# A change to a kernel

A Trainium2 kernel in raw Bass. Each change is traced through the code before it is run; then its result is given, and at the end why.

## The inputs

The reference program's inputs, by name, type and shape:

~~~text
x: float32 [8, 64, 1024]
ctx_2048: float32 [8, 1601, 1024]
mask_BxSx4224_bf0: bool [8, 64, 2112]
L0_xattn_wq: float32 [1024, 1024]
L0_xattn_wk: float32 [1024, 1024]
L0_xattn_wv: float32 [1024, 1024]
L0_xattn_wo: float32 [1024, 1024]
L0_attn_w_qkv: float32 [3072, 1024]
L0_attn_w_out: float32 [1024, 1024]
L0_ffn_Wg: float32 [8, 1024, 1024]
L0_ffn_Wu: float32 [8, 1024, 1024]
L0_ffn_Wd: float32 [8, 1024, 1024]
L0_ffn_Wr: float32 [1024, 8]
L0_ffn_temperature: float32 [1]
~~~

## The kernel

This version passes the check below. Parts that the changes do not touch are left out, as marked.

~~~python
import concourse.bass as bass
from concourse import mybir
from contextlib import ExitStack
F32 = mybir.dt.float32
F32R = mybir.dt.float32r
BF16 = mybir.dt.bfloat16
I32 = mybir.dt.int32
ALU = mybir.AluOpType
ACT = mybir.ActivationFunctionType
AX = mybir.AxisListType
P = 128
B, QL, D, KV = 8, 64, 1024, 1601
C = D // P
TOK = B * QL
TT = TOK // P
H, DH = 16, 64
NE, F = 8, 1024
HALF = 512
UNIT = 2048
RING = 4
AHEAD = RING - 1
KFULL = 3 * HALF
KREM = KV - KFULL
KTAIL = KREM + 1
KEYS = KV + QL
NCH = 14
EPS = 1e-5
U_Q, U_K, U_V = 0, 4, 8
U_KEYS0 = 12
PER_BATCH = 14
U_WO = U_KEYS0 + B * PER_BATCH
U_QKV = U_WO + 4
U_WOUT = U_QKV + 12
U_FFN = U_WOUT + 4
PER_EXPERT = 12
W_FFN = U_FFN - B * PER_BATCH
O_LN1 = 0
O_QK = O_LN1 + 8
O_V = O_QK + 16
O_WO = O_V + 8
O_LN2 = O_WO + 8
O_QKV = O_LN2 + 8
O_WOUT = O_QKV + 24
O_LN3 = O_WOUT + 8
O_FFN = O_LN3 + 8
CAP = 256
NT = CAP // P
ITEMS = 2 * NE
assert NT * P == CAP and 2 * CAP == TOK
ROPE = 3 * DH
LIST = 5
ROUTE = CAP + NE + NE * NE + 3 * TT
SCALE = 1.0 / 32.0
HEAD_SCALE = 0.125
CENTER = 0.36787944117144233
LOWER = 0.21231792754821915
UPPER = 0.5
def released():
    silent, table = 0, []
    def unit(sem, value):
        nonlocal silent
        if sem is None:
            silent += 1
            sem, value = "unit_used", silent
        table.append((sem, value))
    def projection(base, groups):
        for g in range(groups):
            unit(None, 0)
            unit("out_ready", base + 4 * (g + 1))
# ... lines 70 to 89 left out
class Steps:
    def __init__(self, engine, sem):
        self.engine, self.sem, self.n, self.k, self.i, self.per = engine, sem, 0, 0, 0, 0
    def done(self, ins):
        ins.then_inc(self.sem, 1)
        self.k += 1
    def wait(self):
        self.engine.wait_ge(self.sem, self.n + self.k + self.per * self.i)
    def loop(self, i, per):
        self.n, self.k, self.i, self.per = self.n + self.k, 0, i, per
    def end(self, turns):
        assert self.k == self.per, (self.k, self.per)
        self.n, self.k, self.i, self.per = self.n + self.per * turns, 0, 0, 0
def perceiver_block(nc, x_d, ctx_d, keys_d, tail_d, w_d, wr_d, temp_d, ident_d, rope_d, route_d, count_d, out_d):
    with ExitStack() as ctx:
        def sb(name, shape, dt=F32):
            return ctx.enter_context(nc.sbuf_tensor(name, shape, dt))
        def sem(name):
            return ctx.enter_context(nc.semaphore(name))
        new_k_d = nc.dram_tensor("new_keys_t", (P, C, TOK), F32).ap()
        x_mid_d = nc.dram_tensor("x_mid", (P, TT * D), F32).ap()
        new_v_d = nc.dram_tensor("new_values", (TOK, D), F32).ap()
        x_norm_d = nc.dram_tensor("x_norm", (TOK, D), F32).ap()
        ps = ctx.enter_context(nc.psum_tensor("ps", [P, 8, HALF], F32))
        raw = sb("raw", [P, RING, UNIT])
        hi = sb("hi", [P, RING, UNIT], F32R)
        lo = sb("lo", [P, RING, UNIT], F32R)
# ... lines 117 to 123 left out
        eps = sb("eps", [P, 1])
# ... lines 125 to 128 left out
        small = sb("small", [P, 15, TT * NE])
# ... lines 130 to 144 left out
        lo_done = sem("lo_done")
# ... lines 146 to 179 left out
        hpt_ready = sem("hpt_ready")
        hpt_evac = sem("hpt_evac")
        ho_ready = sem("ho_ready")
        ho_hi = sem("ho_hi")
        ho_split = sem("ho_split")
        wr_hi_done = sem("wr_hi_done")
        wr_split = sem("wr_split")
        logits_ready = sem("logits_ready")
        logits_out = sem("logits_out")
        logits_turned = sem("logits_turned")
        z_ready = sem("z_ready")
        ez_ready = sem("ez_ready")
        dist_ready = sem("dist_ready")
        edist_ready = sem("edist_ready")
        silu_done = sem("silu_done")
        rope_loaded = sem("rope_loaded")
        route_loaded = sem("route_loaded")
        count_loaded = sem("count_loaded")
        member_ready = sem("member_ready")
        rank_ready = sem("rank_ready")
        counts_ready = sem("counts_ready")
        routed = sem("routed")
        x_norm_stored = sem("x_norm_stored")
        sel_built = sem("sel_built")
        list_summed = sem("list_summed")
        list_ready = sem("list_ready")
        target_ready = sem("target_ready")
        gathered = [sem(f"gathered{n}") for n in range(NT)]
        rows_turned = sem("rows_turned")
        xg_hi = sem("xg_hi")
        xg_done = sem("xg_done")
        gu_ready = sem("gu_ready")
        h_split = sem("h_split")
        y_ready = sem("y_ready")
        y_done = sem("y_done")
        scattered = sem("scattered")
        pool_passed = sem("pool_passed")
        meta_ready = sem("meta_ready")
        with ExitStack() as phase:
            def pb(name, shape, dt=F32):
                return phase.enter_context(nc.sbuf_tensor(name, shape, dt))
            qs = pb("qs", [P, 2, C, P], F32R)
            pt = pb("pt", [P, NCH, P], F32R)
            S = pb("scores", [P, 2, KEYS])
            lorow = pb("lorow", [QL, 2, HALF])
            olo = pb("olo", [QL, D])
            O = pb("attended", [QL, D])
# ... lines 227 to 230 left out
            wr_raw = pb("wr_raw", [P, C, NE])
            temp = small[:, 14, 31:32]
        with ExitStack() as phase:
            qk = pb("qk", [P, TT, 2 * D])
            sc = pb("head_scores", [P, 2, D])
            qkt = pb("qkt", [P, 2 * C, P])
            pth = pb("pth", [P, H, QL])
            heads = pb("heads", [P, 3, H])
            rope_c = pb("rope_c", [P, ROPE])
            cos_t, sin_t, mask_t = (rope_c[:, j * DH:(j + 1) * DH] for j in range(3))
            hmx, hsum, hinv = (heads[:, j, :] for j in range(3))
            rope_a, rope_b = sc[:, 0, :].rearrange("p (s n) -> p s n", s=2), sc[:, 1, :].rearrange("p (s n) -> p s n", s=2)
            xn2 = sc[:, :, :]
        with ExitStack() as phase:
            with ExitStack() as early:
                def eb(name, shape, dt=F32):
                    return early.enter_context(nc.sbuf_tensor(name, shape, dt))
                rows = eb("rows", [P, NT, D])
                y = eb("y", [P, NT, D])
                sel = eb("sel", [P, TT, CAP], BF16)
                token_w = eb("token_w", [P, TT, ITEMS, LIST], BF16)
                item_list = eb("item_list", [P, TT, LIST], BF16)
                listed = eb("listed", [P, NT, LIST])
                slot_token = eb("slot_token", [P, NT])
                slot_w = eb("slot_w", [P, NT])
                source = eb("source", [P, NT], I32)
                target = eb("target", [P, 2, NT], I32)
                target_w = eb("target_w", [P, NT])
            pb("qk_space", [P, TT, 2 * D])
            h_hi = pb("h_hi", [P, C, CAP], F32R)
            h_lo = pb("h_lo", [P, C, CAP], F32R)
            count_c = pb("count_c", [P, 2 * P])
            earlier, ones = count_c[:, 0:P], count_c[:, P:2 * P]
            route_c = pb("route_c", [P, ROUTE])
            places = route_c[:, 0:CAP]
            expert_ids = route_c[:, CAP:CAP + NE]
            earlier_expert = route_c[:, CAP + NE:CAP + NE + NE * NE]
            token_id, token_p, token_t = (route_c[:, CAP + NE + NE * NE + j * TT:CAP + NE + NE * NE + (j + 1) * TT]
                                          for j in range(3))
        logits_t = xq[0:NE, TT * D:TT * D + TOK]
        silu = xq[:, TT * D:TT * D + 2 * CAP].rearrange("p (s n) -> p s n", s=2)
        xg = act_hi
        def xn_rows(n, t):
            if n == 2 and t >= 2:
                return qkt[:, :, :].rearrange("p (s c) n -> p s (c n)", s=2)[:, t - 2, :]
            return (xn1 if n == 0 else xn2)[:, t % 2, :]
        v = x
        free = released()
        release = {"gu_ready": gu_ready, "y_ready": y_ready, "out_ready": out_ready, "unit_used": unit_used,
                   "s_ready": s_ready, "o_ready": o_ready}
        assert len(free) == U_FFN + NE * PER_EXPERT
        block = ctx.enter_context(nc.Block())
        @block.sync
        def _(sp):
            def load(k, src, per=0, i=0, dst=None):
                if k >= RING:
                    sp.wait_ge(lo_done, k - RING + 1 + per * i)
                sp.dma_start(raw[:, k % RING, :] if dst is None else dst, src).then_inc(landed[k % RING], 16)
            def load_keys(k, b, per=0, i=0, first=False):
                for u in range(6):
                    load(k + u, keys_d[b, u], per, i)
                view = raw[:, (k + 6) % RING, 0:C * (KTAIL + QL)].rearrange("p (c n) -> p c n", c=C)
                load(k + 6, tail_d[b], per, i, view[:, :, 0:KTAIL])
                if first:
                    for s in range(2):
                        sp.wait_ge(kv_stored[s], 16 * 8)
                sp.dma_start(view[:, :, KTAIL:], new_k_d[:, :, bass.ds(b * QL, QL)]).then_inc(new_landed, 16)
            def load_values(k, b, per=0, i=0):
                for u in range(6):
                    load(k + u, ctx_d[b, 2 * P * u:2 * P * (u + 1), :].rearrange("(j p) d -> p j d", p=P), per, i,
                         raw[:, (k + u) % RING, :].rearrange("p (j d) -> p j d", j=2))
                load(k + 6, ctx_d[b, KFULL:KV, :], per, i, raw[0:KREM, (k + 6) % RING, 0:D])
                sp.dma_start(raw[0:QL, (k + 6) % RING, D:2 * D],
                             new_v_d[bass.ds(b * QL, QL), :]).then_inc(new_landed, 16)
# ... lines 305 to 336 left out
        def _(pool):
# ... lines 338 to 358 left out
            for t in range(TT):
                pool.wait_ge(xn_ready, 2 * TT + t + 1)
                pool.dma_start(x_norm_d[t * P:(t + 1) * P, :], xn_rows(2, t)).then_inc(x_norm_stored, 16)
            pool.dma_start(out_d.rearrange("(t p) d -> p t d", p=P), x[:, :, :]).then_inc(scattered, 16)
            def gather(e):
                pool.wait_ge(list_ready, e + 1)
                pool.sem_inc(pool_passed, 1)
                pool.wait_ge(x_norm_stored, 16 * TT)
                for n in range(NT):
                    pool.indirect_dma_start(rows[:, n, :], None, x_norm_d,
                                            bass.IndirectOffsetOnAxis(ap=source[:, n:n + 1], axis=0))\
                        .then_inc(gathered[n], 16)
            def scatter(e):
                for g in range(2):
                    for n in range(NT):
                        pool.wait_ge(y_done, 4 * e + (2 * g + n + 2))
                        pool.sem_inc(pool_passed, 1)
                        pool.wait_ge(scattered, 16)
                        pool.indirect_dma_start(out_d.rearrange("t (g d) -> (t g) d", g=2),
                                                bass.IndirectOffsetOnAxis(ap=target[:, g, n:n + 1], axis=0),
                                                y[:, n, g * HALF:(g + 1) * HALF], None, compute_op=ALU.add)\
                            .then_inc(scattered, 16)
            gather(0)
            for e in range(NE):
                if e + 1 < NE:
                    gather(e + 1)
                scatter(e)
            pool.wait_ge(scattered, 64 * NE + 16)
            pool.wait_ge(meta_ready, 1)
            more = pool.value_load(meta[0:1, 0:1], min_val=0, max_val=NE)
            with pool.If(more > 0):
                with pool.Fori(0, more) as j:
                    gather(j + NE)
                    scatter(j + NE)
                    pool.wait_ge(scattered, 64 * j + (64 * (NE + 1) + 16))
        TURN_BANK = 2
        LIST_BANK = 5
        Y_BANK = (6, 2)
        LN_BANK = (4, 0, 4)
        KEY_LAST, VALUE_LAST = "keys", "values"
        def part(buf, k, kind):
            if kind == KEY_LAST:
                return buf[:, k % RING, 0:C * (KTAIL + QL)]
            if kind == VALUE_LAST:
                return buf[0:KREM, k % RING, :]
            return buf[:, k % RING, :]
        def kind_of(pos):
            return {6: KEY_LAST, 13: VALUE_LAST}.get(pos % PER_BATCH)
        @block.scalar
        def _(act):
            def split(k, per=0, i=0, kind=None, used=None):
                act.wait_ge(landed[k % RING], 16 * (per // RING) * i + 16 * (k // RING + 1))
                if kind:
                    b2 = (k - U_KEYS0 - 6) // 7
                    act.wait_ge(new_landed, 16 * (b2 + 1) + 16 * (per // 7) * i)
                if used:
                    act.wait_ge(*used)
                elif k >= RING:
                    name, value = free[k - RING + per]
                    grows = free[k - RING + 2 * per][1] - value
                    act.wait_ge(release[name], grows * i + (value - grows) if per else value)
                act.activation(part(hi, k, kind), part(raw, k, kind), ACT.Copy).then_inc(hi_done, 1)
            def norm(n, base, after=lambda t: None):
                for t in range(TT):
                    act.wait_ge(stats_ready, TT * n + t + 1)
                    act.activation(std[:, t:t + 1], mv[:, t, 1:2], ACT.Sqrt, bias=eps[:, 0:1]).then_inc(std_ready, 1)
                for j in range(2 * TT):
                    t, h = j // 2, j % 2
                    act.wait_ge(out_ready, base + j + 1)
                    act.activation(act_hi[:, 4 * h:4 * h + 4, t * P:(t + 1) * P],
                                   ps[:, LN_BANK[n] + j % 4, :].rearrange("p (c n) -> p c n", c=4),
                                   ACT.Copy).then_inc(ln_hi, 1)
                    if h:
                        after(t)
            def first_units(t):
                if t > 0:
                    split(t - 1)
            act.wait_ge(eps_set, 1)
            norm(0, O_LN1, first_units)
            act.wait_ge(router_loaded, 16)
            act.activation(wr_hi[:, :, :], wr_raw[:, :, :], ACT.Copy).then_inc(wr_hi_done, 1)
            for k in range(U_Q, U_KEYS0):
                split(k + AHEAD)
            def q_hi(s, b, i=0):
                if s >= 2:
                    act.wait_ge(s_ready, 4 * (s - 1) + 8 * i)
                act.activation(qs[:, s % 2, :, 0:QL], q[:, b, :, :], ACT.Copy).then_inc(q_hi_done, 1)
            def score_rows(s, j, i=0):
                n = 4 * s + j
                w = HALF if j < 3 else KTAIL + QL
                act.wait_ge(s_ready, n + 1 + 8 * i)
                if n >= 2:
                    act.wait_ge(s_evac, n - 1 + 8 * i)
                act.activation(lorow[:, j % 2, 0:w], ps[QL:P, j, 0:w], ACT.Copy).then_inc(lorow_ready, 1)
            def exps(s, i=0):
                act.wait_ge(negmax_ready, s + 1 + 2 * i)
                act.activation(S[0:QL, s % 2, :], S[0:QL, s % 2, :], ACT.Exp, bias=nb[:, s % 2:s % 2 + 1], scale=SCALE,
                               accum_out=sums[:, s % 2:s % 2 + 1]).then_inc(p_ready, 1)
            def ot_hi(s, b, i=0):
                act.wait_ge(ot_ready, s + 1 + 2 * i)
                act.activation(act_hi[:, :, bass.ds(b * QL, QL)], ps[:, 6, :].rearrange("p (c n) -> p c n", c=C),
                               ACT.Copy).then_inc(ot_hi_done, 1)
            def step(s, i=0, loop=False, nxt=True):
                per = 2 * PER_BATCH if loop else 0
                k0 = U_KEYS0 + 7 + PER_BATCH * s
                for pos in range(0 if nxt else 7, PER_BATCH):
# ... lines 465 to 475 left out
                    if pos == (4 if nxt else 7):
                        if not nxt:
                            ot_hi(s - 1, s - 1)
                        for h, (a, e) in enumerate(((0, 8), (8, NCH))):
                            act.wait_ge(pt_ready, 2 * s + h + 1 + 4 * i)
                            act.activation(pt[:, a:e, 0:QL],
                                           ps[:, 4 + h, 0:(e - a) * QL].rearrange("p (k n) -> p k n", n=QL),
                                           ACT.Copy).then_inc(pt_hi_done, 1)
                    if pos == 10 and nxt:
                        exps(s + 1, i)
                    if pos == 8 and nxt:
                        q_hi(s + 2, 2 * i + (s + 2), i)
                    if pos == 13:
                        act.wait_ge(o_ready, s + 1 + 2 * i)
                        act.activation(olo[:, :], ps[QL:P, 6:8, :].rearrange("p a n -> p (a n)"),
                                       ACT.Copy).then_inc(olo_ready, 1)
                if not nxt:
                    split(k + AHEAD)
# ... lines 494 to 502 left out
            with act.Fori(0, 3) as i:
                step(1, i, True)
                step(2, i, True)
            step(7, nxt=False)
            ot_hi(7, 7)
            for k in range(U_WO, U_QKV):
# ... lines 509 to 513 left out
            def heads_t(t):
                for w in range(2):
                    act.wait_ge(tq_ready, 2 * t + w + 1)
                    act.activation(qkt[:, C * w:C * (w + 1), :].rearrange("p c n -> p (c n)"),
                                   ps[:, 2 * w:2 * w + 2, :].rearrange("p a n -> p (a n)"),
                                   ACT.Copy).then_inc(tq_evac, 1)
            def heads_exp(t):
                act.wait_ge(hs_shifted, t + 1)
                act.activation(sc[:, t % 2, :], sc[:, t % 2, :], ACT.Exp).then_inc(hs_exp, 1)
            act.activation(small[:, 14, 30:31], eps[:, :], ACT.Exp)
            heads_t(0)
            heads_t(1)
            heads_exp(0)
            for t in range(TT):
                act.wait_ge(hpt_ready, t + 1)
                for a in range(2):
                    for b in range(2):
                        heads_a = pth[b * QL:(b + 1) * QL, :, :].rearrange("p (m a) n -> p m a n", a=2)[:, :, a, :]
                        act.activation(heads_a, ps[a * QL:(a + 1) * QL, 0:2, :].rearrange("p k (j n) -> p (k j) n", n=P)
                                       [:, :, b * QL:(b + 1) * QL], ACT.Copy).then_inc(hpt_evac, 1)
                if t + 1 < TT:
                    heads_exp(t + 1)
                act.wait_ge(ho_ready, t + 1)
                act.activation(act_hi[:, :, t * P:(t + 1) * P].rearrange("p c (b n) -> p b c n", b=2),
                               ps[:, 6:8, :].rearrange("p b (c n) -> p b c n", c=C), ACT.Copy).then_inc(ho_hi, 1)
                if t + 2 < TT:
                    heads_t(t + 2)
            for k in range(U_WOUT, U_FFN):
                split(k + AHEAD)
            norm(2, O_LN3)
            act.activation(small[:, 14, 29:30], eps[:, :], ACT.Exp).then_inc(y_done, 1)
            act.wait_ge(logits_ready, 1)
            act.activation(logits_t, ps[0:NE, 0, 0:TOK], ACT.Copy).then_inc(logits_out, 1)
            act.wait_ge(z_ready, 1)
            act.activation(small[:, 1, :], small[:, 0, :], ACT.Exp, scale=-1.0).then_inc(ez_ready, 1)
            act.wait_ge(dist_ready, 1)
            act.activation(small[:, 5, :], small[:, 4, :], ACT.Exp, scale=-1.0 / 0.1).then_inc(edist_ready, 1)
            act.activation(small[:, 6, :], small[:, 4, :], ACT.Exp, scale=-1.0 / 0.3).then_inc(edist_ready, 1)
            def turned_hi(e):
                for b in range(4):
                    act.wait_ge(rows_turned, 4 * e + (b + 1))
                    act.activation(xg[:, 2 * b:2 * b + 2, 0:CAP],
                                   ps[:, TURN_BANK + b, :].rearrange("p (c n) -> p c n", c=2),
                                   ACT.Copy).then_inc(xg_hi, 1)
            def item(e, u0, first, more):
                if first:
                    for k in range(AHEAD):
                        split(u0 + k, PER_EXPERT, e)
                    turned_hi(e)
                for k in range(PER_EXPERT):
                    if more or k + AHEAD < PER_EXPERT:
                        split(u0 + k + AHEAD, PER_EXPERT, e, used=(gu_ready, 8 * e + 1) if k == 0 else None)
                    if k < 8:
                        act.wait_ge(gu_ready, 8 * e + (k + 1))
                        act.activation(silu[:, k % 2, :], ps[:, k % 2, 0:CAP], ACT.Silu).then_inc(silu_done, 1)
                    if k == 7 and more:
                        turned_hi(e + 1)
                    if k in (9, 11):
                        g = (k - 9) // 2
                        act.wait_ge(target_ready, e + 1)
                        for n in range(NT):
                            act.wait_ge(y_ready, 4 * e + (2 * g + n + 1))
                            act.activation(y[:, n, g * HALF:(g + 1) * HALF], ps[:, Y_BANK[g] + n, :], ACT.Copy,
                                           scale=target_w[:, n:n + 1]).then_inc(y_done, 1)
            turned_hi(0)
            with act.Fori(0, NE - 1) as e:
                item(e, U_FFN, False, True)
            item(NE - 1, U_FFN, False, False)
            act.wait_ge(meta_ready, 1)
            more = act.value_load(meta[0:1, 0:1], min_val=0, max_val=NE)
            with act.If(more > 0):
                with act.Fori(0, more) as j:
                    item(j + NE, U_FFN, True, False)
        @block.vector
        def _(dve):
            steps = Steps(dve, dve_step)
            def split(k, per=0, i=0, kind=None):
                dve.wait_ge(hi_done, k + 1 + per * i)
                dve.tensor_tensor(part(lo, k, kind), part(raw, k, kind), part(hi, k, kind),
                                  ALU.subtract).then_inc(lo_done, 1)
            def norm(n, base, rows, after=lambda t: None):
                def normalise(t):
                    dve.wait_ge(std_ready, TT * n + t + 1)
                    steps.done(dve.reciprocal(rstd[:, t:t + 1], std[:, t:t + 1]))
                    steps.wait()
                    if t >= 2 and n < 2:
                        dve.wait_ge(out_ready, base + 2 * (t - 2) + 2)
                    dve.tensor_scalar(xn_rows(n, t), x[:, t, :], mv[:, t, 0:1], rstd[:, t:t + 1],
                                      ALU.subtract, ALU.mult).then_inc(xn_ready, 1)
                def transposed_lo(t):
                    for h in range(2):
                        j = 2 * t + h
                        to = (slice(None), slice(4 * h, 4 * h + 4), slice(t * P, (t + 1) * P))
                        dve.wait_ge(ln_hi, 2 * TT * n + j + 1)
                        dve.tensor_tensor(act_lo[to], ps[:, LN_BANK[n] + j % 4, :].rearrange("p (c n) -> p c n", c=4),
                                          act_hi[to], ALU.subtract).then_inc(evacuated, 1)
                for t in range(TT):
                    rows(t)
                    for h in range(2):
                        steps.done(dve.bn_stats(stats[:, t, h, :], x[:, t, h * HALF:(h + 1) * HALF]))
                    steps.wait()
                    dve.bn_aggr(mv[:, t, :], stats[:, t, :, :].rearrange("p h n -> p (h n)")).then_inc(stats_ready, 1)
                    if t in (1, 2) or (n == 2 and t == 3):
                        normalise(t - 1)
                if n == 2:
                    normalise(3)
                for t in range(TT):
                    transposed_lo(t)
                    if n < 2 and t < 2:
                        normalise(2 + t)
                    after(t)
            dve.memset(eps[:, :], EPS).then_inc(eps_set, 1)
            def first_units(t):
                if t > 0:
                    split(t - 1)
# ... lines 629 to 654 left out
            def q_lo(s, b, i=0):
                dve.wait_ge(q_hi_done, s + 1 + 2 * i)
                dve.tensor_tensor(qs[:, s % 2, :, QL:P], q[:, b, :, :], qs[:, s % 2, :, 0:QL],
                                  ALU.subtract).then_inc(q_split, 1)
            def score_add(s, j, i=0):
                n = 4 * s + j
                w = HALF if j < 3 else KTAIL + QL
                at = j * HALF if j < 3 else KFULL - 1
                dve.wait_ge(lorow_ready, n + 1 + 8 * i)
                if j == 3:
                    dve.wait_ge(s_evac, n + 8 * i)
                dve.tensor_tensor(S[0:QL, s % 2, at:at + w], ps[0:QL, j, 0:w], lorow[:, j % 2, 0:w],
                                  ALU.add).then_inc(s_evac, 1)
            def row_max(s, i=0):
                dve.wait_ge(s_evac, 4 * s + 4 + 8 * i)
                steps.done(dve.tensor_reduce(mx[:, s % 2:s % 2 + 1], S[0:QL, s % 2, :], AX.X, ALU.max))
                steps.wait()
                dve.tensor_scalar(nb[:, s % 2:s % 2 + 1], mx[:, s % 2:s % 2 + 1], -SCALE, None,
                                  ALU.mult).then_inc(negmax_ready, 1)
            def ot_lo(s, b, i=0):
                dve.wait_ge(ot_hi_done, s + 1 + 2 * i)
                dve.tensor_tensor(act_lo[:, :, bass.ds(b * QL, QL)], ps[:, 6, :].rearrange("p (c n) -> p c n", c=C),
                                  act_hi[:, :, bass.ds(b * QL, QL)], ALU.subtract).then_inc(ot_split, 1)
            def step(s, i=0, loop=False, nxt=True):
                per = 2 * PER_BATCH if loop else 0
                k0 = U_KEYS0 + 7 + PER_BATCH * s
                for pos in range(0 if nxt else 7, PER_BATCH):
# ... lines 682 to 704 left out
                    if pos == 13:
                        dve.wait_ge(olo_ready, s + 1 + 2 * i)
                        dve.tensor_tensor(O[:, :], ps[0:QL, 6:8, :].rearrange("p a n -> p (a n)"), olo[:, :],
                                          ALU.add).then_inc(o_evac, 1)
                        steps.done(dve.reciprocal(rinv[:, s % 2:s % 2 + 1], sums[:, s % 2:s % 2 + 1]))
                        dve.wait_ge(o_evac, s + 1 + 2 * i)
# ... lines 711 to 732 left out
            def residual(u0, base, first_bank, n, ln_base):
                def add(g, t):
                    dve.wait_ge(out_ready, base + g * TT + t + 1)
                    to = x[:, t, g * HALF:(g + 1) * HALF]
                    dve.tensor_tensor(to, ps[:, (first_bank + 4 * g) % 8 + t, :], to, ALU.add).then_inc(evacuated, 1)
                def rows(t):
                    add(1, t)
                    dve.wait_ge(evacuated, base + TT + t + 1)
# ... lines 741 to 752 left out
            def rope(g, t, i):
# ... lines 754 to 765 left out
                steps.wait()
                dve.tensor_tensor(qk[:, t, bass.ds(i * D + g * HALF, HALF)], a, b, ALU.add).then_inc(evacuated, 1)
            with dve.Fori(0, 2) as i:
                steps.loop(i, 24)
# ... lines 770 to 784 left out
            def heads_scores(t):
                dve.wait_ge(hs_ready, t + 1)
                s3 = sc[:, t % 2, :].rearrange("p (h n) -> p h n", n=DH)
                dve.scalar_tensor_tensor(out=s3, in0=ps[:, 4:6, :].rearrange("p a (c n) -> p (a c) n", n=DH),
                                         scalar=HEAD_SCALE, in1=mask_t.unsqueeze(1).to_broadcast([P, H, DH]),
                                         op0=ALU.mult, op1=ALU.add).then_inc(hs_used, 1)
                dve.wait_ge(hs_used, t + 1)
                steps.done(dve.tensor_reduce(hmx, s3, AX.X, ALU.max))
                steps.wait()
                dve.tensor_tensor(s3, s3, hmx.unsqueeze(2).to_broadcast([P, H, DH]),
                                  ALU.subtract).then_inc(hs_shifted, 1)
            def heads_norm(t):
                s3 = sc[:, t % 2, :].rearrange("p (h n) -> p h n", n=DH)
                dve.wait_ge(hs_exp, t + 1)
                steps.done(dve.tensor_reduce(hsum, s3, AX.X, ALU.add))
                steps.wait()
                steps.done(dve.reciprocal(hinv, hsum))
                steps.wait()
                dve.tensor_tensor(s3, s3, hinv.unsqueeze(2).to_broadcast([P, H, DH]),
                                  ALU.mult).then_inc(hp_ready, 1)
            def heads_out(t):
                dve.wait_ge(ho_hi, t + 1)
                to = [a[:, :, t * P:(t + 1) * P].rearrange("p c (b n) -> p b c n", b=2) for a in (act_lo, act_hi)]
                dve.tensor_tensor(to[0], ps[:, 6:8, :].rearrange("p b (c n) -> p b c n", c=C), to[1],
                                  ALU.subtract).then_inc(ho_split, 1)
# ... lines 810 to 818 left out
            def sm(j):
                return small[:, j, :]
            def sm3(j):
                return small[:, j, :].rearrange("p (t e) -> p t e", e=NE)
            def dep(ins):
                steps.done(ins)
                steps.wait()
# ... lines 826 to 852 left out
            dep(dve.scalar_tensor_tensor(out=sm(13), in0=sm(11), scalar=2.0, in1=sm(6),
                                         op0=ALU.is_lt, op1=ALU.mult))
            def normalised(j, at):
                dep(dve.tensor_reduce(small[:, 14, at:at + TT], sm3(j), AX.X, ALU.add))
                dep(dve.tensor_scalar(small[:, 14, at:at + TT], small[:, 14, at:at + TT], 1e-8, None, ALU.max))
                dep(dve.reciprocal(small[:, 14, at + TT:at + 2 * TT], small[:, 14, at:at + TT]))
                dep(dve.tensor_tensor(sm3(j), sm3(j),
                                      small[:, 14, at + TT:at + 2 * TT].unsqueeze(2).to_broadcast([P, TT, NE]),
                                      ALU.mult))
# ... lines 862 to 871 left out
            def three_parts(items):
                w, rest = item_w[:, :, items], item_slot[:, :, items]
                dep(dve.tensor_copy(token_w[:, :, items, 2], w))
                dep(dve.tensor_tensor(rest, w, token_w[:, :, items, 2], ALU.subtract))
                dep(dve.tensor_copy(token_w[:, :, items, 3], rest))
                dep(dve.tensor_tensor(token_w[:, :, items, 4], rest, token_w[:, :, items, 3], ALU.subtract))
# ... lines 878 to 891 left out
            def build_list(e, of, later=True):
                if later:
                    dve.wait_ge(list_summed, e)
                for t in range(TT):
                    dve.tensor_scalar(sel[:, t, :], places, item_slot[:, t, of], None,
                                      ALU.is_equal).then_inc(sel_built, 1)
                dve.tensor_copy(item_list[:, :, :], token_w[:, :, of, :].rearrange("p t a k -> p t (a k)"))\
                   .then_inc(sel_built, 1)
            def take_list(e, later=True):
                dve.wait_ge(list_summed, e + 1)
                dep(dve.tensor_copy(listed[:, :, :], ps[:, LIST_BANK, 0:NT * 8].rearrange("p (n k) -> p n k", k=8)
                                    [:, :, 0:LIST]))
                if later:
                    dve.wait_ge(rows_turned, 4 * e)
                dve.tensor_tensor(source[:, :], listed[:, :, 0], listed[:, :, 1], ALU.add).then_inc(list_ready, 1)
                steps.done(dve.tensor_tensor(slot_token[:, :], listed[:, :, 0], listed[:, :, 1], ALU.add))
                dep(dve.tensor_tensor(slot_w[:, :], listed[:, :, 3], listed[:, :, 4], ALU.add))
                dep(dve.tensor_tensor(slot_w[:, :], slot_w[:, :], listed[:, :, 2], ALU.add))
            def take_target(e):
                dve.wait_ge(scattered, 64 * e + 16)
                for g in range(2):
                    steps.done(dve.tensor_scalar(target[:, g, :], slot_token[:, :], 2.0, float(g), ALU.mult, ALU.add))
                steps.wait()
                dve.tensor_copy(target_w[:, :], slot_w[:, :]).then_inc(target_ready, 1)
            build_list(0, slice(0, 1), False)
            count, number, has = (small[:, 2, j * NE:(j + 1) * NE] for j in range(3))
            dve.tensor_copy(count, ps[:, 1, 0:NE]).then_inc(routed, 1)
            take_list(0, False)
            dve.wait_ge(routed, 1)
            dep(dve.tensor_scalar(has, count, float(CAP), None, ALU.is_gt))
            dep(dve.memset(number[:, 0:1], 0.0))
            for e in range(NE - 1):
                dep(dve.tensor_tensor(number[:, e + 1:e + 2], number[:, e:e + 1], has[:, e:e + 1], ALU.add))
            one = small[:, 6:8, :].rearrange("p a (x e) -> p (a x) e", e=NE)
            for j in range(NE):
                steps.done(dve.scalar_tensor_tensor(out=one[:, j, :], in0=number, scalar=float(j), in1=has,
                                                    op0=ALU.is_equal, op1=ALU.mult))
            steps.wait()
            over = small[:, 3, :].rearrange("p (t e) -> p t e", e=NE)
            dep(dve.tensor_scalar(over, item_slot[:, :, 0:NE], float(CAP), None, ALU.subtract))
            both = small[:, 8:10, :].rearrange("p a (x e) -> p (a x) e", e=NE)
            for src, to in ((sm3(5), item_w), (over, item_slot)):
                for t in range(TT):
                    dep(dve.tensor_tensor(both, one, src[:, t:t + 1, :].to_broadcast([P, NE, NE]), ALU.mult))
                    dep(dve.tensor_reduce(to[:, t, NE:ITEMS], both, AX.X, ALU.add))
                if to is item_w:
                    three_parts(slice(NE, ITEMS))
            dep(dve.tensor_tensor(both, one, expert_ids.unsqueeze(1).to_broadcast([P, NE, NE]), ALU.mult))
            dep(dve.tensor_reduce(small[:, 10, 1:NE + 1], both, AX.X, ALU.add))
            dep(dve.tensor_reduce(small[:, 10, 0:1], has, AX.X, ALU.add))
            dve.tensor_copy(meta[:, :], small[:, 10, 0:NE + 1]).then_inc(meta_ready, 1)
            dve.wait_ge(meta_ready, 1)
            def turned_lo(e):
                for b in range(4):
                    dve.wait_ge(xg_hi, 4 * e + (b + 1))
                    dve.tensor_tensor(xg[:, 2 * b:2 * b + 2, CAP:2 * CAP],
                                      ps[:, TURN_BANK + b, :].rearrange("p (c n) -> p c n", c=2),
                                      xg[:, 2 * b:2 * b + 2, 0:CAP], ALU.subtract).then_inc(xg_done, 1)
            def item(e, u0, first, more):
                if first:
                    for k in range(AHEAD):
                        split(u0 + k, PER_EXPERT, e)
                    build_list(e, bass.ds(e, 1))
                    take_list(e)
                    turned_lo(e)
                take_target(e)
                for k in range(PER_EXPERT):
                    if more or k + AHEAD < PER_EXPERT:
                        split(u0 + k + AHEAD, PER_EXPERT, e)
                    if k < 8:
                        dve.wait_ge(silu_done, 8 * e + (k + 1))
                        steps.done(dve.tensor_tensor(silu[:, k % 2, :], ps[:, k % 2, CAP:2 * CAP],
                                                     silu[:, k % 2, :], ALU.mult))
                        steps.wait()
                        steps.done(dve.tensor_copy(h_hi[:, k, :], silu[:, k % 2, :]))
                        steps.wait()
                        dve.tensor_tensor(h_lo[:, k, :], silu[:, k % 2, :], h_hi[:, k, :],
                                          ALU.subtract).then_inc(h_split, 1)
                    if k == 1 and more:
                        build_list(e + 1, bass.ds(e + 1, 1))
                    if k == 3 and more:
                        take_list(e + 1)
                    if k == 7 and more:
                        turned_lo(e + 1)
            turned_lo(0)
            with dve.Fori(0, NE - 1) as e:
                steps.loop(e, 22)
                item(e, U_FFN, False, True)
                steps.end(NE - 1)
            item(NE - 1, U_FFN, False, False)
            more = dve.value_load(meta[0:1, 0:1], min_val=0, max_val=NE)
            with dve.If(more > 0):
                with dve.Fori(0, more) as j:
                    steps.loop(j, 22)
                    item(j + NE, U_FFN, True, False)
                    steps.end(0)
        @block.tensor
        def _(pe):
            def unit_ready(k, per=0, i=0):
                pe.wait_ge(lo_done, k + 1 + per * i)
            def three(out, a_hi, a_lo, b_hi, b_lo, first, last):
                pe.matmul(out, a_hi, b_hi, start=first, stop=False)
                pe.matmul(out, a_hi, b_lo, start=False, stop=False)
                return pe.matmul(out, a_lo, b_hi, start=False, stop=last)
            def norm(n, base, t):
                if n == 0 and t == 0:
                    pe.wait_ge(ident_loaded, 16)
                pe.wait_ge(xn_ready, TT * n + t + 1)
                for h in range(2):
                    j = 2 * t + h
                    if j >= 4 or n > 0:
                        pe.wait_ge(evacuated, base + j - 3 if j >= 4 else base - TT)
                    for c in range(4):
                        ins = pe.transpose(ps[:, LN_BANK[n] + j % 4, c * P:(c + 1) * P],
                                           xn_rows(n, t)[:, (4 * h + c) * P:(4 * h + c + 1) * P], ident)
                    ins.then_inc(out_ready, 1)
            def stationary_unit(k, out, wait, per=0, i=0):
                unit_ready(k, per, i)
                for j in range(2):
                    wait(j)
                    for c in range(C):
                        at = slice(j * D + c * P, j * D + (c + 1) * P)
                        ins = three(ps[:, out(j), :], hi[:, k % RING, at], lo[:, k % RING, at],
                                    act_hi[:, c, :], act_lo[:, c, :], c == 0, c == C - 1)
                    yield ins
            def projection(u0, base, first_bank=4, per=0, i=0, out_per=0, before=lambda half, t: None):
                for g in range(2):
                    bank = (first_bank + 4 * g) % 8
# ... lines 1020 to 1043 left out
                    def bank_free(j):
                        pe.wait_ge(evacuated, O_QK + 2 * k + j - 3 + 8 * i)
# ... lines 1046 to 1070 left out
            def turned(out, rows, after_wait):
                if after_wait:
                    return pe.matmul(out, rows, ident[0:QL, 0:QL], start=True, stop=True)
                return pe.transpose(out, rows, ident[0:QL, 0:QL])
            def turn_o(s, i=0):
                pe.wait_ge(o_norm, s + 1 + 2 * i)
                for c in range(C):
                    ins = turned(ps[:, 6, c * QL:(c + 1) * QL], O[:, c * P:(c + 1) * P], c == 0)
                ins.then_inc(ot_ready, 1)
            def step(s, i=0, loop=False, nxt=True):
                per = 2 * PER_BATCH if loop else 0
                k0 = U_KEYS0 + 7 + PER_BATCH * s
# ... lines 1083 to 1129 left out
            step(7, nxt=False)
            def before_wo(half, t):
                if half == 0 and t == 0:
                    pe.wait_ge(ot_split, B - 2)
                    pe.wait_ge(s_evac, 4 * B)
                elif half == 0 and t == 2:
                    turn_o(7)
                elif half == 0 and t == 3:
                    pe.wait_ge(ot_split, B)
            projection(U_WO, O_WO, 0, before=before_wo)
            def before_qkv(half, t):
                pe.wait_ge(evacuated, O_LN2 + 2 * t + half + 1)
                if half == 0 and t < 2:
                    norm(1, O_LN2, t + 2)
# ... lines 1144 to 1193 left out
            for n in range(2):
                pe.wait_ge(evacuated, O_LN3 + TT * (n + 1))
                cols = slice(n * (TOK // 2), (n + 1) * (TOK // 2))
                for c in range(C):
                    ins = three(ps[0:NE, 0, cols], wr_hi[:, c, :], wr_lo[:, c, :], act_hi[:, c, cols],
                                act_lo[:, c, cols], c == 0, c == C - 1)
            ins.then_inc(logits_ready, 1)
# ... lines 1201 to 1206 left out
            pe.wait_ge(count_loaded, 16)
            member = small[:, 0, :].rearrange("p (t e) -> p t e", e=NE)
            for t in range(TT):
                ins = pe.matmul(ps[:, 1, 0:NE], ones, member[:, t, :], start=(t == 0), stop=(t == TT - 1))
            ins.then_inc(counts_ready, 1)
            ins = pe.matmul(ps[:, 0, 0:TT * NE], earlier, small[:, 0, :], start=True, stop=False)
            for t in range(1, TT):
                for u in range(t):
                    ins = pe.matmul(ps[:, 0, t * NE:(t + 1) * NE], ones, member[:, u, :],
                                    start=False, stop=(t == TT - 1 and u == t - 1))
            ins.then_inc(rank_ready, 1)
            def list_item(e):
                pe.wait_ge(sel_built, (TT + 1) * e + (TT + 1))
                for n in range(NT):
                    for t in range(TT):
                        ins = pe.matmul(ps[:, LIST_BANK, 8 * n:8 * n + LIST], sel[:, t, n * P:(n + 1) * P],
                                        item_list[:, t, :], start=(t == 0), stop=(t == TT - 1))
                ins.then_inc(list_summed, 1)
            def turn_rows(e):
                pe.wait_ge(list_ready, e + 1)
                for n in range(NT):
                    pe.wait_ge(gathered[n], 16 * e + 16)
                for b in range(4):
                    for c in range(2):
                        for n in range(NT):
                            ins = pe.transpose(ps[:, TURN_BANK + b, c * CAP + n * P:c * CAP + (n + 1) * P],
                                               rows[:, n, (2 * b + c) * P:(2 * b + c + 1) * P], ident)
                    ins.then_inc(rows_turned, 1)
            def item(e, u0, first, more):
                if first:
                    pe.wait_ge(y_done, 4 * e + 1)
                    list_item(e)
                    turn_rows(e)
                pe.wait_ge(xg_done, 4 * e + 4)
                for f in range(8):
                    k = u0 + f
                    unit_ready(k, PER_EXPERT, e)
                    if f >= 2:
                        pe.wait_ge(h_split, 8 * e + (f - 1))
                    elif f == 0:
                        pe.wait_ge(routed, 1)
                    for j in range(2):
                        for c in range(C):
                            at = slice(j * D + c * P, j * D + (c + 1) * P)
                            ins = three(ps[:, f % 2, j * CAP:(j + 1) * CAP], hi[:, k % RING, at], lo[:, k % RING, at],
                                        xg[:, c, 0:CAP], xg[:, c, CAP:2 * CAP], c == 0, c == C - 1)
                    ins.then_inc(gu_ready, 1)
                    if f == 2 and more:
                        list_item(e + 1)
                if more:
                    pe.wait_ge(y_done, 4 * e + 1)
                    turn_rows(e + 1)
                for g in range(2):
                    for half in range(2):
                        k = u0 + 8 + 2 * g + half
                        if g == 0:
                            pe.wait_ge(h_split, 8 * e + 4 * (half + 1))
                        elif half == 0 and more:
                            pe.wait_ge(xg_done, 4 * e + 8)
                        if half == 0:
                            pe.wait_ge(y_done, 4 * e + 1)
                        unit_ready(k, PER_EXPERT, e)
                        for n in range(NT):
                            for c in range(4):
                                cc = 4 * half + c
                                rows_of = slice(n * P, (n + 1) * P)
                                cols = slice(c * HALF, (c + 1) * HALF)
                                ins = three(ps[:, Y_BANK[g] + n, :], h_hi[:, cc, rows_of], h_lo[:, cc, rows_of],
                                            hi[:, k % RING, cols], lo[:, k % RING, cols], cc == 0, cc == C - 1)
                            if half == 1:
                                ins.then_inc(y_ready, 1)
                        if half == 0:
                            ins.then_inc(unit_used, 1)
            list_item(0)
            turn_rows(0)
            with pe.Fori(0, NE - 1) as e:
                item(e, U_FFN, False, True)
            item(NE - 1, U_FFN, False, False)
            pe.wait_ge(meta_ready, 1)
            more = pe.value_load(meta[0:1, 0:1], min_val=0, max_val=NE)
            with pe.If(more > 0):
                with pe.Fori(0, more) as j:
                    item(j + NE, U_FFN, True, False)
def kernel(**inputs):
    import numpy as np
# ... lines 1292 to 1294 left out
    def stationary(w):
        return w.reshape(C, P, -1, P).transpose(2, 1, 0, 3).reshape(-1, P, D)
    def pairs(a, b):
        return np.stack([a, b], axis=2).reshape(-1, P, UNIT)
    def moving(w):
        return w.reshape(2, 4, P, -1, HALF).transpose(3, 0, 2, 1, 4).reshape(-1, P, UNIT)
# ... lines 1301 to 1324 left out
    at = CAP + NE + NE * NE
# ... lines 1326 to 1346 left out
    args = [nc.dram_tensor(k, v.shape, F32, kind="ExternalInput").ap() for k, v in arrays.items()]
    out = nc.dram_tensor("out", (TOK, D), F32, kind="ExternalOutput").ap()
# ... lines 1349 to 1352 left out
~~~

## The check

Each version is built for the chip and then run in the instruction-level simulator with its race detector on. The run must end, and the outputs must be finite and agree with the reference within bounds. A version can fail by a data race, a semaphore race, a deadlock, NaN or inf, wrong values, a read of memory that it has not written, or a refusal by the build. The simulator fills memory that was never written with NaN and refuses most reads of bytes that still belong to an earlier tile.

## Change 1, to the kernel above

~~~diff
--- before.py
+++ after.py
@@ -192,6 +192,8 @@
         dist_ready = sem("dist_ready")
         edist_ready = sem("edist_ready")
         silu_done = sem("silu_done")
+        gu_lo_done = sem("gu_lo_done")
+        gu_summed = sem("gu_summed")
         rope_loaded = sem("rope_loaded")
         route_loaded = sem("route_loaded")
         count_loaded = sem("count_loaded")
@@ -247,6 +249,7 @@
                     return early.enter_context(nc.sbuf_tensor(name, shape, dt))
                 rows = eb("rows", [P, NT, D])
                 y = eb("y", [P, NT, D])
+                gu_space = eb("gu_space", [P, 4, 2, CAP])
                 sel = eb("sel", [P, TT, CAP], BF16)
                 token_w = eb("token_w", [P, TT, ITEMS, LIST], BF16)
                 item_list = eb("item_list", [P, TT, LIST], BF16)
@@ -269,6 +272,8 @@
                                           for j in range(3))
         logits_t = xq[0:NE, TT * D:TT * D + TOK]
         silu = xq[:, TT * D:TT * D + 2 * CAP].rearrange("p (s n) -> p s n", s=2)
+        gu_lo = gu_space[:, 0:2, :, :]
+        gu = gu_space[:, 2:4, :, :]
         xg = act_hi
         def xn_rows(n, t):
             if n == 2 and t >= 2:
@@ -391,9 +396,9 @@
                     gather(j + NE)
                     scatter(j + NE)
                     pool.wait_ge(scattered, 64 * j + (64 * (NE + 1) + 16))
-        TURN_BANK = 2
+        TURN_BANK = 4
         LIST_BANK = 5
-        Y_BANK = (6, 2)
+        Y_BANK = (0, 2)
         LN_BANK = (4, 0, 4)
         KEY_LAST, VALUE_LAST = "keys", "values"
         def part(buf, k, kind):
@@ -565,7 +570,10 @@
                         split(u0 + k + AHEAD, PER_EXPERT, e, used=(gu_ready, 8 * e + 1) if k == 0 else None)
                     if k < 8:
                         act.wait_ge(gu_ready, 8 * e + (k + 1))
-                        act.activation(silu[:, k % 2, :], ps[:, k % 2, 0:CAP], ACT.Silu).then_inc(silu_done, 1)
+                        act.activation(gu_lo[:, k % 2, :, :], ps[:, 2 * (k % 2):2 * (k % 2) + 2, CAP:2 * CAP],
+                                       ACT.Copy).then_inc(gu_lo_done, 1)
+                        act.wait_ge(gu_summed, 8 * e + (k + 1))
+                        act.activation(silu[:, k % 2, :], gu[:, k % 2, 0, :], ACT.Silu).then_inc(silu_done, 1)
                     if k == 7 and more:
                         turned_hi(e + 1)
                     if k in (9, 11):
@@ -954,13 +962,18 @@
                     build_list(e, bass.ds(e, 1))
                     take_list(e)
                     turned_lo(e)
-                take_target(e)
+                if first:
+                    take_target(e)
                 for k in range(PER_EXPERT):
                     if more or k + AHEAD < PER_EXPERT:
                         split(u0 + k + AHEAD, PER_EXPERT, e)
                     if k < 8:
+                        dve.wait_ge(gu_lo_done, 8 * e + (k + 1))
+                        dve.tensor_tensor(gu[:, k % 2, :, :], ps[:, 2 * (k % 2):2 * (k % 2) + 2, 0:CAP],
+                                          gu_lo[:, k % 2, :, :], ALU.add).then_inc(gu_summed, 1)
+                        dve.wait_ge(gu_summed, 8 * e + (k + 1))
                         dve.wait_ge(silu_done, 8 * e + (k + 1))
-                        steps.done(dve.tensor_tensor(silu[:, k % 2, :], ps[:, k % 2, CAP:2 * CAP],
+                        steps.done(dve.tensor_tensor(silu[:, k % 2, :], gu[:, k % 2, 1, :],
                                                      silu[:, k % 2, :], ALU.mult))
                         steps.wait()
                         steps.done(dve.tensor_copy(h_hi[:, k, :], silu[:, k % 2, :]))
@@ -969,6 +982,8 @@
                                           ALU.subtract).then_inc(h_split, 1)
                     if k == 1 and more:
                         build_list(e + 1, bass.ds(e + 1, 1))
+                    if k == 3 and not first:
+                        take_target(e)
                     if k == 3 and more:
                         take_list(e + 1)
                     if k == 7 and more:
@@ -1242,14 +1257,16 @@
                     k = u0 + f
                     unit_ready(k, PER_EXPERT, e)
                     if f >= 2:
-                        pe.wait_ge(h_split, 8 * e + (f - 1))
+                        pe.wait_ge(gu_summed, 8 * e + (f - 1))
                     elif f == 0:
                         pe.wait_ge(routed, 1)
                     for j in range(2):
                         for c in range(C):
                             at = slice(j * D + c * P, j * D + (c + 1) * P)
-                            ins = three(ps[:, f % 2, j * CAP:(j + 1) * CAP], hi[:, k % RING, at], lo[:, k % RING, at],
-                                        xg[:, c, 0:CAP], xg[:, c, CAP:2 * CAP], c == 0, c == C - 1)
+                            bank = 2 * (f % 2) + j
+                            pe.matmul(ps[:, bank, :], hi[:, k % RING, at], xg[:, c, :], start=c == 0, stop=False)
+                            ins = pe.matmul(ps[:, bank, 0:CAP], lo[:, k % RING, at], xg[:, c, 0:CAP],
+                                            start=False, stop=c == C - 1)
                     ins.then_inc(gu_ready, 1)
                     if f == 2 and more:
                         list_item(e + 1)
~~~

### Trace

1. Hunks in order.
 - Two semaphores are added, `gu_lo_done` and `gu_summed`.
 - `gu_space` [P,4,2,256] F32 (8 KiB per partition) joins the `early` group. `gu_lo` and `gu` are its two halves.
 - `TURN_BANK` goes 2→4 (banks 4..7) and `Y_BANK` (6,2)→(0,2) (banks 0,1 and 2,3). `LIST_BANK` stays 5.
 - ScalarE copies columns 256:512 of a bank pair to `gu_lo`, waits `gu_summed`, then applies Silu to `gu`.
 - VectorE adds columns 0:256 to `gu_lo`. The product reads `gu[:, k % 2, 1, :]`.
 - `take_target` moves to k == 3 for items that are not `first`.
 - TensorE waits `gu_summed` instead of `h_split` for f >= 2, and writes banks `2 * (f % 2) + j` with a 512-wide and a 256-wide matmul.

2. Arithmetic. `xg[:, c, :]` is 512 wide, high part then low part. The first matmul gives hi·xhi | hi·xlo with `start=c == 0`, and the second adds lo·xhi into columns 0:256. The sum of the halves is the former three products. Each output is one 2 KiB bank, with one start per bank. Values are right.

3. Operands. The VectorE add has one PSUM input and one SBUF input. ScalarE reads [P,2,256] across two banks, and the shapes match `gu_lo[:, k % 2, :, :]`. VectorE's read waits `gu_lo_done`, so those two engines do not meet in the bank.

4. New SBUF. `rows` 8, `y` 8, `gu_space` 8 and `sel` 2 KiB plus about 1 KiB of small tiles make roughly 27 KiB, inside the 32 KiB of `qk_space`. `gu_lo` slot k%2 is rewritten at k+2, after ScalarE has waited `gu_summed` for k+1. `gu` is rewritten at k+2, after VectorE waited `silu_done` for k. Both are written before they are read.

5. `take_target(e)` at k == 3 precedes `take_list(e + 1)`, so `slot_token` and `slot_w` are still item e's. Does its wait on `scattered, 64 * e + 16` lock up? The pool reaches `gather(e + 1)` only after `scatter(e - 1)` was issued, and those scatters need no later list. Item 0 needs 16, item 6 needs 400: both come from earlier items. Step counts are 16+2+4 = 22 per loop trip, as before. No cycle here.

6. Banks 4..7 against the list bank. `list_item(e + 1)` at f == 2 writes bank 5. Its former contents, turn block b=1, were read before `xg_done, 4 * e + 4`, which TensorE waits at the item's start. `turn_rows(e + 1)` waits `list_ready, e + 2`, which VectorE gives after `take_list` has copied out of bank 5. Ordered.

7. Gate/up reuse among themselves. f=2 writes banks 0,1 after `gu_summed` 8e+1; f=7 writes 2,3 after `gu_summed` 8e+6, which covers k=5. VectorE's add waits `gu_lo_done`, so ScalarE's read is covered as well. Covered for f = 2..7.

8. Y group 0 now writes `Y_BANK[0] + n` = banks 0,1. Their last gate/up contents are f=6's. Their readers are ScalarE's `gu_lo` copy at k=6 and VectorE's add at k=6 (`gu_summed` = 8e+7). What does TensorE wait for before the first of these writes, at g=0, half=0?
 - f=7's `gu_summed, 8 * e + 7 - 1`: k=5 only.
 - `h_split, 8 * e + 4 * (half + 1)` = 8e+4: k=3 only.
 - `y_done, 4 * e + 1`: the preceding item's outputs.
 - `unit_ready(u0 + 8)`: VectorE splits that unit in iteration 5, ahead of its k=5 work.
 - `turn_rows(e + 1)`: `list_ready` e+2 comes from k=3, and `gathered` follows from it.
 
 None reaches 8e+7. In item 0 the numbers are `h_split` ≥ 4 and `gu_summed` ≥ 6, with 7 needed.

9. Could program order on TensorE help? f=7 and the turn matmuls lie between, but that is only time; it says nothing about ScalarE or VectorE. The Trainium skill's page on PSUM has a TensorE write and another engine's access to one bank × quadrant at once as a collision, with no arbitration by the hardware. The former Y banks 6,7 were separate from gate/up banks 0,1, so `h_split` 8e+4 was enough for the `h_hi` operands. With banks 0,1 it no longer is.

10. Group 1, banks 2,3 against f=7: g=0, half=1 waits `h_split` 8e+8, so k=7 is finished in both engines. Closed for both values of `more`.

11. Next item's f=0 writes banks 0,1, where Y group 0 of item e was. ScalarE reads those at k=9. TensorE's f=0 waits `xg_done, 4 * e + 4` (in next-item numbering), given by VectorE at its k=7, and `unit_ready(u0 + 12)`. ScalarE splits unit u0+12 at k=9 *before* its y copies in that same iteration. There is no `y_done` wait until `turn_rows`, after f=7. So nothing orders f=0 after the y copies. Likewise f=1 writes banks 2,3: unit u0+13 is split at k=10, before the k=11 copies of group 1. f=2 and f=3 come too late to matter.

12. Overflow items with `first` begin with `y_done, 4 * e + 1`, so step 11's hole is closed there. Step 8's hole is present in every item, the last one included.

13. Weighing: no lock-up, shape or value fault appears in the printed lines. Two unordered bank reuses do. The first met is in item 0: Y group 0 into banks 0,1 against the k=6 reads. The second is at item 1's f=0 and f=1 against ScalarE's y copies. Both are missing waits on any schedule, though actual overlap depends on timing. The forecast is a data race in PSUM.

Verdict before the run: it fails with a data race (chance of passing: 7 in 100).

### Result

The version failed with a data race.

~~~text
PsumBankConflict: PSUM bank conflict (core 0): PE WRITE(ps) and the earlier DVE READ(ps) both use PSUM bank 0, partitions 0-31, and nothing orders them: the earlier instruction is DVE instruction #624 and engine PE is only synchronized with DVE instructions through #619.
Prior Instruction I-3375 : DVE TensorTensor wait:S[gu_lo_done]>=R[DVE_tmp_3372] out=[dt.float32@gu_space_set+1024:[[2048, 128], [1, 512]]] in=[dt.float32@ps_set:[[4096, 128], [512, 2], [1, 256]], dt.float32@gu_space_set:[[2048, 128], [1, 512]]] op=AluOpType.add  update:S[gu_summed]++1
Current Instruction I-6845 :  PE Matmult wait:S[lo_done]>=R[PE_tmp_6842] out=[dt.float32@ps_set:[[4096, 128], [1, 512]]] in=[dt.float32r@hi_set:[[8192, 128], [1, 512]], dt.float32r@h_hi_set:[[2048, 128], [1, 128]]] start_tensor_calc=True stop_tensor_calc=False tile_size=(128, 128) tile_position=(0, 0) 
~~~

## Trying a fix

Step 8 found this: PE writes bank 0 for Y group 0 while DVE #624, the k=6 add into `gu`, is unordered; PE knows DVE only through #619. The repair needs `gu_summed` 8e+7 there. Step 11's reuse needs `y_done` 4e+1 at f=0.

~~~diff
--- before.py
+++ after.py
@@ -1261,4 +1261,5 @@
                     elif f == 0:
                         pe.wait_ge(routed, 1)
+                        pe.wait_ge(y_done, 4 * e + 1)
                     for j in range(2):
                         for c in range(C):
@@ -1278,4 +1279,6 @@
                         k = u0 + 8 + 2 * g + half
                         if g == 0:
+                            if half == 0:
+                                pe.wait_ge(gu_summed, 8 * e + 7)
                             pe.wait_ge(h_split, 8 * e + 4 * (half + 1))
                         elif half == 0 and more:
~~~

`gu_summed` 8e+7 covers the k=6 add and, through `gu_lo_done`, ScalarE's copy. `y_done` 4e+1 covers all four output copies of the preceding item, and item 0 finds the initial 1. Neither count depends on work queued behind its wait: ScalarE's splits before those copies need only units that TensorE has already released. Group 1 keeps `h_split` 8e+8. The remaining risk is an ordering that the removed `h_split` waits gave in left-out lines. Chance of passing: 88 in 100.

The patched version passed the check.

The pass bears out `gu_summed` 8e+7 and shows no second fault; the patched version was not run on a chip. Both reuses are cured, with more order than needed at f=0: banks 0 and 1 need only 4e-1, the previous item's group-0 copies, and 4e+1 is needed from f=1. The overlap of f=0 with group 1's copies is given up. No run tested the f=0 hunk alone.

## Why change 1 failed

A bank × quadrant taken over from another stage may be written only once the readers of its last contents have finished; the Trainium skill's PSUM page gives this for the chip, where a TensorE write meeting a VectorE read in one bank and quadrant raises PSUM_COLLISION, and colliding readers mostly get wrong data. The harm depends on timing: a write that overlaps the read collides with it, and a write that lands before the read replaces the sums that the read needs. Before the change, separate banks kept group 0 clear of the gate/up readers, so its `h_split` waits only had to cover `h_hi` and `h_lo`.

The trace in hindsight. The forecast was right, and step 8 decided it. One detail is false: step 5 says that item 0's count of 16 comes from earlier items, but it comes from the pool's own store, `pool.dma_start(out_d.rearrange("(t p) d -> p t d", p=P), x[:, :, :]).then_inc(scattered, 16)`; its conclusion, no lock-up, stands. Step 11's second hole, the next item's f=0 and f=1 against ScalarE's y copies, is not named by the message and was not run on its own. The patched version closes it with one wait at f=0, which also stands ahead of f=1 on TensorE.

To carry over. When PSUM banks are reassigned so that one stage writes where another stage's results stood, check that the writer waits for the readers of the last contents of that very bank and quadrant, since a wait sized for the operands or for the two-slot rotation may stop short of them.
